# A change to a kernel

A Trainium2 kernel in raw Bass. Each change is traced through the code before it is run; then its result is given, and at the end why.

## The inputs

The reference program's inputs, by name, type and shape:

~~~text
x: float32 [6250, 256]
src: int32 [100000]
dst: int32 [100000]
L0_gnn_Wq: float32 [256, 256]
L0_gnn_bq: float32 [256]
L0_gnn_Wk: float32 [256, 256]
L0_gnn_bk: float32 [256]
L0_gnn_Wv: float32 [256, 256]
L0_gnn_bv: float32 [256]
L0_gnn_Wo: float32 [256, 256]
L0_gnn_bo: float32 [256]
L0_gnn_W1: float32 [256, 512]
L0_gnn_b1: float32 [512]
L0_gnn_W2: float32 [512, 256]
L0_gnn_b2: float32 [256]
L0_gnn_bn1_g: float32 [256]
L0_gnn_bn1_b: float32 [256]
L0_gnn_bn2_g: float32 [256]
L0_gnn_bn2_b: float32 [256]
L1_gnn_w1: float32 [256, 512]
L1_gnn_b1: float32 [512]
L1_gnn_eps1: float32 []
L1_gnn_w2: float32 [512, 512]
L1_gnn_b2: float32 [512]
L1_gnn_eps2: float32 []
L1_gnn_w3: float32 [512, 256]
L1_gnn_b3: float32 [256]
L1_gnn_eps3: float32 []
~~~

## The kernel

This version passes the check below. Parts that the changes do not touch are left out, as marked.

~~~python
import concourse.bass as bass
from concourse import mybir
from contextlib import ExitStack
import itertools
from collections import namedtuple
F32 = mybir.dt.float32
F32R = mybir.dt.float32r
BF16 = mybir.dt.bfloat16
I32 = mybir.dt.int32
ALU = mybir.AluOpType
ACT = mybir.ActivationFunctionType
AX = mybir.AxisListType
N = 6250
E = 100000
D = 256
# ... lines 16 to 19 left out
P = 128
NB = 125
BLOCKS = N // NB
PAIRS = BLOCKS // 2
# ... lines 24 to 26 left out
T = 17
# ... lines 28 to 42 left out
ROWS = CAP // ROW
FAR = 1.0e6
OV = 32
CHUNK = NB
CHUNKS_G = 5
# ... lines 48 to 53 left out
PIECE = 4
HIGH = -4096
WAIT_REGISTERS = itertools.count()
def wait_apart(engine, sem, value, least):
    if not isinstance(value, int):
        held = engine.alloc_register(f"wait_value{next(WAIT_REGISTERS)}")
        engine.reg_mov(held, value)
        value = engine.snap(held, min_val=1, max_val=1 << 20)
    engine.wait_ge(sem, least)
    engine.wait_ge(sem, value)
class InOrder:
    def __init__(self, engine, sem):
        self.engine, self.sem, self.n = engine, sem, 0
    def step(self, instruction):
        self.n += 1
        instruction.then_inc(self.sem, 1)
        self.engine.wait_ge(self.sem, self.n)
    def restart(self):
        if self.n:
            self.engine.sem_clear(self.sem)
        self.n = 0
def build(nc, x, src, dst, Wq, bq, Wk, bk, Wv, bv, Wo, bo, W1, b1, W2, b2, g1, be1, g2, be2,
# ... lines 76 to 82 stand in the diff
    pairs = nc.dram_tensor("pair_records", (E // ROW + ROWS, 2 * ROW), F32).ap()
    adjacency = nc.dram_tensor("adjacency", (DENSE, P, BLOCKS * NB), BF16).ap()
    spare = nc.dram_tensor("spare", (16, P), F32).ap()
    spare_rows = iter(range(16))
    with ExitStack() as ctx:
# ... lines 88 to 124 stand in the diff
        wo_sb = early_sb("wo_sb", [P, 2, D])
        wf1_sb = early_sb("wf1_sb", [P, 2, DFF])
        wf2_sb = early_sb("wf2_sb", [P, 4, D])
        def phase_semaphores(phase):
            taken = []
            def clear():
                nc.clear_and_free_semaphores(taken)
                nc.all_engine_barrier()
            def sem(name):
                taken.append(nc.alloc_semaphore(name))
                return taken[-1]
            phase.callback(clear)
            return sem
        def first_store(engine, stored):
            n = next(spare_rows)
            engine.dma_start(spare[n:n + 1, :], identity[0:1, :]).then_inc(stored, 16)
        def block_rows(table, b):
            return table[bass.ds(b * NB, NB), :]
        def node_columns(k, b):
            return hT[:, k, bass.ds(b * NB, NB)]
# ... lines 145 to 164 left out
            def piece(at, n):
                return arena[0:EP, at:at + n]
# ... lines 167 to 459 left out
            def pair(name):
                return [sem(f"{name}{s}") for s in range(2)]
            def tiles(name, shape):
                return [phase.enter_context(nc.sbuf_tensor(f"{name}{s}", shape, F32)) for s in range(2)]
            x_loaded, x_used = pair("x_loaded"), pair("x_used")
            var_ready, std_ready = sem("var_ready"), sem("std_ready")
# ... lines 466 to 468 left out
            x_sb, norm, row = tiles("x_sb", [NB, D]), tiles("norm", [NB, D]), tiles("row", [NB, TW])
            hTs, qk = tiles("hTs", [P, 2, NB]), tiles("qk", [NB, 2 * D])
            six, two = tiles("six", [NB, 6]), tiles("two", [NB, 2])
            std, head_sum = tiles("std", [NB, 1]), tiles("head_sum", [NB, HEADS])
# ... lines 473 to 475 left out
            def _(sp):
                with sp.Fori(0, PAIRS) as i:
                    for s in range(2):
                        sp.wait_ge(x_used[s], i + 1)
                        sp.dma_start(x_sb[s][:, :], block_rows(x, 2 * i + s)).then_inc(x_loaded[s], 16)
# ... lines 481 to 555 left out
        with ExitStack() as phase:
            sem = phase_semaphores(phase)
            def pair(name):
                return [sem(f"a_{name}{s}") for s in range(2)]
            def tiles(name, shape, dt=F32):
                return [phase.enter_context(nc.sbuf_tensor(f"a_{name}{s}", shape, dt)) for s in range(2)]
# ... lines 562 to 568 left out
            node_ready, spread_ready, shifted_ready, weights_ready = (pair("node_ready"), pair("spread_ready"), pair("shifted_ready"),
# ... lines 570 to 574 left out
# ... lines 575 to 580 stand in the diff
            biasT, scanned = tiles("biasT", [HEADS, P]), tiles("scanned", [HEADS, P + 1])
            ends, ends_parts = tiles("ends", [P, T, HEADS]), tiles("ends_parts", [P, 3, T, HEADS + 1], BF16)
# ... lines 583 to 594 left out
            CHUNKS = [(c, min(c + 4, T)) for c in range(0, T, 4)]
# ... lines 596 to 604 left out
            def counters(engine, name):
                regs = [engine.alloc_register(f"{name}{s}") for s in range(2)]
                for r in regs:
                    engine.reg_mov(r, 0)
                return regs
            def count_of(engine, reg):
                return engine.snap(reg, min_val=0, max_val=MOST)
# ... lines 612 to 1046 left out
        with ExitStack() as phase:
            sem = phase_semaphores(phase)
            def pair(name):
                return [sem(f"f_{name}{s}") for s in range(2)]
# ... lines 1051 to 1097 left out
                def rectify(s, i):
                    act.wait_ge(up_ready[s], i + 1)
                    for m in range(4):
                        act.activation(hidden[s][:, m, :], up_ps[s][m // 2][:, (m % 2) * NU:(m % 2 + 1) * NU], ACT.Relu,
                                       bias=b1T[:, m:m + 1]).then_inc(hidden_ready[s], 1)
# ... lines 1103 to 1107 left out
            def _(pe):
# ... lines 1109 to 1124 left out
                with pe.Fori(0, UNIT_PAIRS) as i:
                    up(1, i)
                    down(0, i)
# ... lines 1128 to 1250 stand in the diff
                def pair(name):
                    return [sem(f"l{n}_{name}{s}") for s in range(2)]
                def tiles(name, shape, dt=F32, count=2):
# ... lines 1254 to 1261 stand in the diff
                rows_loaded = [sem(f"l{n}_rows_loaded{r}") for r in range(2)]
                rows_cut, rows_higher, rows_lower = sem(f"l{n}_rows_cut"), sem(f"l{n}_rows_higher"), sem(f"l{n}_rows_lower")
                own_loaded, own_used = pair("own_loaded"), pair("own_used")
                onehot_ready, sums_ready, sums_read, z_ready = (pair("onehot_ready"), pair("sums_ready"), pair("sums_read"),
# ... lines 1266 to 1269 left out
                dve_order = sem(f"dve_order{6 + n}")
# ... lines 1271 to 1280 stand in the diff
                hiddenT = [piece(P, 2036 + s * 500, 4 * NB).rearrange("p (k n) -> p k n", n=NB) for s in range(2)]
                x1_sb = tiles("x1_sb", [NB, D]) if last_layer else None
# ... lines 1283 to 1301 stand in the diff
                            if 0 <= b - lag < BLOCKS:
                                stage(place(b - lag, j))
# ... lines 1304 to 1320 left out
                def counters(engine, name):
                    regs = [engine.alloc_register(f"{name}{n}_{t}") for t in range(2)]
# ... lines 1323 to 1328 stand in the diff
                    return engine.snap(reg, min_val=0, max_val=E)
                @block.sync
                def _(sp):
                    rounds, few = counters(sp, "sp_r"), counters(sp, "sp_f")
                    def load_weights():
# ... lines 1334 to 1344 left out
                    def load_records(k):
# ... lines 1346 to 1349 left out
                        with sp.Fori(lo, hi, RE) as at:
                            sp.wait_ge(round_gathered[k.t], count_of(sp, rounds[k.t]) + 1)
                            sp.dma_start(record[k.t][:, :, :].rearrange("p j c -> p (j c)"),
                                         edges[bass.ds(at, RE), :].rearrange("(p j) c -> p (j c)", j=T)).then_inc(record_loaded[k.t], 16)
                            sp.reg_add(rounds[k.t], rounds[k.t], 1)
                    def load_own(k):
                        sp.wait_ge(own_used[k.s], k.i + 1)
                        sp.dma_start(own[k.s][:, :], block_rows(table, k.b)).then_inc(own_loaded[k.s], 16)
                        if last_layer:
                            sp.wait_ge(x1_used[k.s], k.i + 1)
                            sp.dma_start(x1_sb[k.s][:, :], block_rows(x1, k.b)).then_inc(x1_loaded[k.s], 16)
                    def load_rows():
                        load_weights()
                        for m, (h0, h1) in enumerate(PIECES):
                            if m >= 2:
                                sp.wait_ge(rows_lower, m - 1)
# ... lines 1366 to 1375 stand in the diff
                            before = few_of(pool, few[k.t])
# ... lines 1377 to 1382 left out
                    def gather(k):
                        if k.dense:
                            gather_few(k)
# ... lines 1386 to 1410 stand in the diff
                            dve.wait_ge(rows_loaded[m % 2], (m // 2 + 1) * 32)
# ... lines 1412 to 1417 left out
                            dve.tensor_tensor(rows_sb[:, h0:h1, D:2 * D], taken[m % 2][:, 0:h1 - h0, :], cut[:, 0:h1 - h0, :],
                                              ALU.subtract).then_inc(rows_lower, 1)
# ... lines 1420 to 1423 left out
                    def onehot_few(k):
                        lo, hi = edge_range(dve, k)
                        with dve.Fori(lo, hi, OV) as at:
# ... lines 1427 to 1431 left out
                            dve.tensor_scalar(few_onehot[k.t][:, :], column[0:OV, 0:NB], few_relative[k.t][:, :], None,
                                              ALU.is_equal).then_inc(few_ready[k.t], 1)
                            dve.reg_add(few[k.t], few[k.t], 1)
                            order.restart()
                    def onehots(k):
# ... lines 1437 to 1440 left out
                        with dve.Fori(lo, hi, RE) as at:
                            before = count_of(dve, rounds[k.t])
# ... lines 1443 to 1466 stand in the diff
                            dve.wait_ge(stored[s], (k.i + 1) * 16)
                            order.step(dve.tensor_tensor(result[s][:, :], z[s][:, :], x1_sb[s][:, :], ALU.add))
                            dve.sem_inc(result_ready[s], 1)
                            dve.sem_inc(x1_used[s], 1)
                        else:
                            dve.sem_inc(z_ready[s], 1)
                        order.restart()
                    over_steps(dve, [(onehots, 0), (finish, 1)], split_rows)
                @block.scalar
                def _(act):
                    for s in range(2):
                        act.sem_inc(result_ready[s], 1)
# ... lines 1479 to 1481 left out
                    def mark_rows():
                        for m, (h0, h1) in enumerate(PIECES):
                            act.wait_ge(rows_cut, m + 1)
                            act.activation(rows_sb[:, h0:h1, 0:D], cut[:, 0:h1 - h0, :], ACT.Copy).then_inc(rows_higher, 1)
# ... lines 1486 to 1496 left out
                    def cast_first(k):
                        if k.dense:
                            for r in range(RING):
                                cast_part(k.u, r)
                            for r in range(RING):
                                load_part(k.u, RING + r)
# ... lines 1503 to 1513 left out
                    def rectify(k):
                        act.wait_ge(hidden_product[k.s], k.i + 1)
                        for m in range(4):
                            act.activation(hiddenT[k.s][:, m, :], hidden_ps[k.s][:, m * NB:(m + 1) * NB], ACT.Relu,
                                           bias=c1T[:, m:m + 1]).then_inc(hidden_ready[k.s], 1)
                    def store(k):
                        s = k.s
                        if not last_layer:
                            act.wait_ge(product[s], k.i + 1)
                            act.wait_ge(stored[s], (k.i + 1) * 16)
                            act.activation(result[s][:, :], product_ps[s][0:NB, 0:width], ACT.Copy).then_inc(result_ready[s], 1)
                        act.wait_ge(result_ready[s], k.i + 2)
# ... lines 1526 to 1532 stand in the diff
                        over_steps(act, [(cast_second, 0), (cast_first, -1), (store, 1)])
                    for s in range(2):
# ... lines 1535 to 1543 stand in the diff
# ... lines 1544 to 1546 left out
# ... lines 1547 to 1556 stand in the diff
# ... lines 1557 to 1563 left out
                            with pe.Fori(lo, hi, OV) as at:
# ... lines 1565 to 1567 left out
                                pe.matmul(total, few_onehot[k.t][:, :], few_rows[k.t][:, :], start=False, stop=False,
# ... lines 1569 to 1587 stand in the diff
# ... lines 1588 to 1609 left out
        def wide_layer(n, table, w):
            k_tiles = w // P
            with ExitStack() as phase:
                sem = phase_semaphores(phase)
                def pair(name):
                    return [sem(f"l{n}_{name}{s}") for s in range(2)]
                def tiles(name, shape):
                    return [phase.enter_context(nc.sbuf_tensor(f"l{n}_{name}{s}", shape, F32)) for s in range(2)]
                QUARTERS = [(0, 4), (4, 8), (8, 12), (12, T)]
                NQ = len(QUARTERS)
                record_loaded, round_gathered, quarters_used = pair("record_loaded"), pair("round_gathered"), pair("quarters_used")
                rows_gathered = [[sem(f"l{n}_rows_gathered{s}_{q}") for q in range(NQ)] for s in range(2)]
                onehot_ready, sums_ready, sums_read, z_ready = (pair("onehot_ready"), pair("sums_ready"), pair("sums_read"),
                                                                pair("z_ready"))
                own_loaded, own_used, sum_turned, zT_ready = pair("own_loaded"), pair("own_used"), pair("sum_turned"), pair("zT_ready")
                product, result_ready, stored = pair("product"), pair("result_ready"), pair("stored")
                dve_order = sem(f"dve_order{6 + n}")
                own, z = tiles("own", [NB, w]), tiles("z", [NB, w])
                zT = tiles("zT", [P, k_tiles, NB])
                result = tiles("result", [NB, D])
# ... lines 1630 to 1637 stand in the diff
                        for stage, lag in stages:
                            if 0 <= b - lag < BLOCKS:
                                stage((b - lag) % 2, j + (b - lag) // 2)
# ... lines 1641 to 1652 left out
                def counters(engine, name):
                    regs = [engine.alloc_register(f"{name}{n}_{s}") for s in range(2)]
                    for r in regs:
                        engine.reg_mov(r, 0)
                    return regs
                def count_of(engine, reg):
                    return engine.snap(reg, min_val=0, max_val=4 * BLOCKS)
# ... lines 1660 to 1751 left out
                def _(pe):
# ... lines 1753 to 1782 left out
                    def down(s, i):
# ... lines 1784 to 1787 left out
# ... lines 1788 to 1793 stand in the diff
        'L0_gnn_W1', 'L0_gnn_b1', 'L0_gnn_W2', 'L0_gnn_b2', 'L0_gnn_bn1_g', 'L0_gnn_bn1_b', 'L0_gnn_bn2_g', 'L0_gnn_bn2_b',
        'L1_gnn_w1', 'L1_gnn_b1', 'L1_gnn_eps1', 'L1_gnn_w2', 'L1_gnn_b2', 'L1_gnn_eps2', 'L1_gnn_w3', 'L1_gnn_b3', 'L1_gnn_eps3']
def kernel(**inputs):
# ... lines 1797 to 1801 left out
    for name in _INS:
# ... lines 1803 to 1806 left out
        args.append(nc.dram_tensor(f"in_{name}", a.shape, mybir.dt.from_np(a.dtype), kind="ExternalInput").ap())
# ... lines 1808 to 1811 left out
~~~

## The check

Each version is built for the chip and then run in the instruction-level simulator with its race detector on. The run must end, and the outputs must be finite and agree with the reference within bounds. A version can fail by a data race, a semaphore race, a deadlock, NaN or inf, wrong values, a read of memory that it has not written, or a refusal by the build. The simulator fills memory that was never written with NaN and refuses most reads of bytes that still belong to an earlier tile.

## Change 1, to the kernel above

~~~diff
--- before.py
+++ after.py
@@ -76,7 +76,7 @@
           w1, c1, eps1, w2, c2, eps2, w3, c3, eps3, out):
     edges = nc.dram_tensor("edge_records", (E + RE, REC), I32).ap()
     table0 = nc.dram_tensor("table0", (N, TW), F32).ap()
-    table1 = nc.dram_tensor("table1", (N, D), F32).ap()
+    table1 = nc.dram_tensor("table1", (N, 2 * D), F32R).ap()
     table2 = nc.dram_tensor("table2", (N, HID), F32).ap()
     table3 = nc.dram_tensor("table3", (N, D), F32).ap()
     x1 = nc.dram_tensor("x1", (N, D), F32).ap()
@@ -88,37 +88,37 @@
         def sb(name, shape, dt=F32):
             return ctx.enter_context(nc.sbuf_tensor(name, shape, dt))
         banks = [ctx.enter_context(nc.psum_tensor(f"bank{n}", [P, 512], F32)) for n in range(8)]
-        arena = sb("arena", [P, 2 * N])
+        columns = ctx.enter_context(ExitStack())
+        arena = columns.enter_context(nc.sbuf_tensor("arena", [P, 2 * N], F32, side="right"))
         hT = arena[:, :].rearrange("p (k n) -> p k n", k=2)
-        onehot = [sb(f"onehot{s}", [P, T, NB]) for s in range(2)]
         record = [sb(f"record{s}", [P, T, REC], I32) for s in range(2)]
         relative = [sb(f"relative{s}", [P, T]) for s in range(2)]
         identity = sb("identity", [P, P])
-        identity_bf = sb("identity_bf", [P, P], BF16)
         column = sb("column", [P, P])
         minus_base = sb("minus_base", [P, BLOCKS])
         zeros = sb("zeros", [P, 512], BF16)
-        end_mask = sb("end_mask", [P, T])
         eps_ln = sb("eps_ln", [P, 1])
         eps_bn = sb("eps_bn", [P, 1])
         first_edge = sb("first_edge", [1, BLOCKS + 1], I32)
         dense_ends = sb("dense_ends", [1, 2, BLOCKS], I32)
-        code_base = sb("code_base", [CHUNK, CHUNKS_G])
-        group_rows = sb("group_rows", [P, CHUNKS_G, ROWS], I32)
         moments = sb("moments", [P, 2, 2])
         gain = sb("gain", [P, 2])
         shift = sb("shift", [P, 2])
         spread = sb("spread", [P, 2])
-        boT = sb("boT", [P, 2])
-        b1T = sb("b1T", [P, 4])
         b2T = sb("b2T", [P, 2])
         bnT = sb("bnT", [P, 4, 2])
         c1T = sb("c1T", [P, 4])
         one_eps = sb("one_eps", [P, 3])
+        stats = sb("stats", [P, 2, BLOCKS, 6])
         early = ctx.enter_context(ExitStack())
         def early_sb(name, shape, dt=F32):
             return early.enter_context(nc.sbuf_tensor(name, shape, dt))
-        stats = early_sb("stats", [P, 2, BLOCKS, 6])
+        identity_bf = early_sb("identity_bf", [P, P], BF16)
+        end_mask = early_sb("end_mask", [P, T])
+        code_base = early_sb("code_base", [CHUNK, CHUNKS_G])
+        group_rows = early_sb("group_rows", [P, CHUNKS_G, ROWS], I32)
+        boT = early_sb("boT", [P, 2])
+        b1T = early_sb("b1T", [P, 4])
         scores = early_sb("scores", [NB, BLOCKS, HEADS])
         wqkv_sb = early_sb("wqkv_sb", [P, 2, 3 * D])
         bqkv_sb = early_sb("bqkv_sb", [NB, 3 * D])
@@ -575,6 +575,7 @@
             tables_ready = sem("tables_ready")
             dve_order = sem("dve_order3")
             gathered0 = [t[:, :] for t in tiles("gathered", [P, T * TW])]
+            onehot = tiles("onehot", [P, T, NB])
             onehot_bf, onehotT = tiles("onehot_bf", [P, T, P], BF16), tiles("onehotT", [NB, T, P], BF16)
             last_flag, reset, data = tiles("last_flag", [P, T]), tiles("reset", [P, HEADS, T]), tiles("data", [P, HEADS, T])
             local, bias = tiles("local", [P, HEADS, T]), tiles("bias", [P, HEADS])
@@ -1128,123 +1129,152 @@
                     up(0, i + 1)
                     down(1, i)
                 down(0, UNIT_PAIRS)
+        early.close()
+        first_rows = ctx.enter_context(ExitStack())
+        rows_first = first_rows.enter_context(nc.sbuf_tensor("rows_first", [NB, BLOCKS, 2 * D], F32R))
+        Place = namedtuple("Place", "b s i dense t u")
         with ExitStack() as phase:
             sem = phase_semaphores(phase)
             def pair(name):
                 return [sem(f"g_{name}{s}") for s in range(2)]
-            def tiles(name, shape):
-                return [phase.enter_context(nc.sbuf_tensor(f"g_{name}{s}", shape, F32)) for s in range(2)]
-            variance_ready, spread_ready = sem("g_variance"), sem("g_spread")
-            x_loaded, x_used, normed, turned = pair("x_loaded"), pair("x_used"), pair("normed"), pair("turned")
-            var_ready, std_ready = pair("var_ready"), pair("std_ready")
-            x1_ready, x1_stored, centred, h_ready, h_stored = (pair("x1_ready"), pair("x1_stored"), pair("centred"),
-                                                               pair("h_ready"), pair("h_stored"))
+            def tiles(name, shape, count=2):
+                return [phase.enter_context(nc.sbuf_tensor(f"g_{name}{s}", shape, F32)) for s in range(count)]
+            variance_ready, spread_ready, affine_ready = sem("g_variance"), sem("g_spread"), sem("g_affine")
+            x_loaded = [sem(f"g_x_loaded{u}") for u in range(4)]
+            normed, turned, stats_ready, std_ready = pair("normed"), pair("turned"), pair("stats_ready"), pair("std_ready")
+            x1_ready, centred = pair("x1_ready"), pair("centred")
+            x1_stored = [sem(f"g_x1_stored{u}") for u in range(4)]
+            h_ready, upper_cut, upper_ready, lower_ready = pair("h_ready"), pair("upper_cut"), pair("upper_ready"), pair("lower_ready")
+            rows_stored = sem("g_rows_stored")
             dve_order = sem("dve_order5")
-            x_sb, yT, x1_sb, norm, h_sb = (tiles("x_sb", [NB, D]), tiles("yT", [P, 2, NB]), tiles("x1_sb", [NB, D]),
-                                           tiles("norm", [NB, D]), tiles("h_sb", [NB, D]))
+            x_sb = tiles("x_sb", [NB, D], 4)
+            yT, x1_sb, norm, h_sb, upper = (tiles("yT", [P, 2, NB]), tiles("x1_sb", [NB, D], 4), tiles("norm", [NB, D]),
+                                            tiles("h_sb", [NB, D]), tiles("upper", [NB, D]))
             six, two, std = tiles("six", [NB, 6]), tiles("two", [NB, 2]), tiles("std", [NB, 1])
             y_ps = banks[0:2]
             block = phase.enter_context(nc.Block())
+            HEAD = 8
+            def place(b, j=0):
+                return Place(j * 4 + b, b % 2, j * 2 + b // 2, None, b % 4, j + b // 4)
+            def over_steps(engine, stages):
+                def step(b, j=0):
+                    for stage, lag in stages:
+                        if 0 <= b - lag < BLOCKS:
+                            stage(place(b - lag, j))
+                for b in range(HEAD):
+                    step(b)
+                with engine.Fori(0, (BLOCKS - HEAD) // 4) as j:
+                    for b in range(HEAD, HEAD + 4):
+                        step(b, j)
+                for b in range(BLOCKS - (BLOCKS - HEAD) % 4, BLOCKS + 7):
+                    step(b)
             @block.sync
             def _(sp):
-                with sp.Fori(0, PAIRS) as i:
-                    for s in range(2):
-                        sp.wait_ge(x_used[s], i + 1)
-                        sp.dma_start(x_sb[s][:, :], block_rows(x, 2 * i + s)).then_inc(x_loaded[s], 16)
+                def load_x(k):
+                    if not isinstance(k.b, int) or k.b >= 4:
+                        sp.wait_ge(turned[k.s], k.i)
+                    sp.dma_start(x_sb[k.t][:, :], block_rows(x, k.b)).then_inc(x_loaded[k.t], 16)
+                over_steps(sp, [(load_x, 0)])
+            @block.scalar
+            def _(act):
+                for s in range(2):
+                    act.sem_inc(x1_ready[s], 1)
+                    act.sem_inc(h_ready[s], 1)
+                    act.sem_inc(upper_ready[s], 1)
+                act.wait_ge(variance_ready, 1)
+                act.activation(spread[:, :], moments[:, :, 1], ACT.Sqrt, bias=eps_bn[:, :]).then_inc(spread_ready, 1)
+                act.wait_ge(affine_ready, 1)
+                def affine(k):
+                    act.wait_ge(turned[k.s], k.i + 1)
+                    for m in range(2):
+                        last = act.activation(yT[k.s][:, m, :], node_columns(m, k.b), ACT.Identity, bias=shift[:, m:m + 1],
+                                              scale=gain[:, m:m + 1])
+                    last.then_inc(normed[k.s], 1)
+                def keep_x1(k):
+                    act.wait_ge(turned[k.s], k.i + 2)
+                    act.wait_ge(x1_stored[k.t], (k.u + 1) * 16)
+                    if not isinstance(k.b, int) or k.b >= 4:
+                        act.wait_ge(centred[k.s], k.i)
+                    act.activation(x1_sb[k.t][:, :], y_ps[k.s][0:NB, 0:D], ACT.Copy).then_inc(x1_ready[k.s], 1)
+                def deviation(k):
+                    act.wait_ge(stats_ready[k.s], k.i + 1)
+                    act.wait_ge(centred[k.s], k.i + 1)
+                    act.activation(std[k.s][:, :], two[k.s][:, 1:2], ACT.Sqrt, bias=eps_ln[0:NB, :]).then_inc(std_ready[k.s], 1)
+                def rectify(k):
+                    act.wait_ge(centred[k.s], k.i + 2)
+                    act.wait_ge(lower_ready[k.s], k.i + 1)
+                    act.activation(h_sb[k.s][:, :], norm[k.s][:, :], ACT.Relu).then_inc(h_ready[k.s], 1)
+                def keep_upper(k):
+                    act.wait_ge(upper_cut[k.s], k.i + 1)
+                    act.activation(rows_first[:, bass.ds(k.b, 1), 0:D].rearrange("p o c -> p (o c)"), upper[k.s][:, :],
+                                   ACT.Copy).then_inc(upper_ready[k.s], 1)
+                over_steps(act, [(affine, 0), (keep_x1, 1), (deviation, 2), (rectify, 4), (keep_upper, 6)])
+            @block.tensor
+            def _(pe):
+                for s in range(2):
+                    pe.sem_inc(turned[s], 1)
+                def turn_and_add(k):
+                    pe.wait_ge(normed[k.s], k.i + 1)
+                    pe.wait_ge(x_loaded[k.t], k.u * 16 + 16)
+                    pe.wait_ge(x1_ready[k.s], k.i + 1)
+                    for m in range(2):
+                        pe.matmul(y_ps[k.s][0:NB, m * P:(m + 1) * P], yT[k.s][:, m, :], identity[:, :], start=True, stop=False)
+                        last = pe.matmul(y_ps[k.s][0:NB, m * P:(m + 1) * P], identity[0:NB, 0:NB], x_sb[k.t][:, m * P:(m + 1) * P],
+                                         start=False, stop=True)
+                    last.then_inc(turned[k.s], 1)
+                over_steps(pe, [(turn_and_add, 0)])
             @block.vector
             def _(dve):
                 order = InOrder(dve, dve_order)
                 norm_affine(dve, order, 1, UNITS, variance_ready, spread_ready)
+                dve.sem_inc(affine_ready, 1)
+                for s in range(2):
+                    dve.sem_inc(centred[s], 1)
+                    dve.sem_inc(lower_ready[s], 1)
                 order.restart()
-                for s in range(2):
-                    dve.sem_inc(x_used[s], 1)
-                    dve.sem_inc(std_ready[s], 1)
-                def affine(s, i):
-                    for m in range(2):
-                        order.step(dve.tensor_scalar(yT[s][:, m, :], node_columns(m, 2 * i + s), gain[:, m:m + 1], shift[:, m:m + 1],
-                                                     ALU.mult, ALU.add))
-                    dve.sem_inc(normed[s], 1)
+                def spread_of(k):
+                    dve.wait_ge(x1_ready[k.s], k.i + 2)
+                    order.step(dve.bn_stats(six[k.s][:, :], x1_sb[k.t][:, :]))
+                    order.step(dve.bn_aggr(two[k.s][:, :], six[k.s][:, :]))
+                    dve.sem_inc(stats_ready[k.s], 1)
+                def centre(k):
+                    dve.wait_ge(std_ready[k.s], k.i + 1)
+                    dve.wait_ge(h_ready[k.s], k.i + 1)
+                    order.step(dve.reciprocal(std[k.s][:, :], std[k.s][:, :]))
+                    order.step(dve.tensor_scalar(norm[k.s][:, :], x1_sb[k.t][:, :], two[k.s][:, 0:1], std[k.s][:, 0:1],
+                                                 ALU.subtract, ALU.mult))
+                    dve.sem_inc(centred[k.s], 1)
+                def split(k):
+                    dve.wait_ge(h_ready[k.s], k.i + 2)
+                    dve.wait_ge(upper_ready[k.s], k.i + 1)
+                    order.step(dve.tensor_scalar(upper[k.s][:, :].bitcast(I32), h_sb[k.s][:, :].bitcast(I32), HIGH, None,
+                                                 ALU.bitwise_and))
+                    dve.sem_inc(upper_cut[k.s], 1)
+                    dve.tensor_tensor(rows_first[:, bass.ds(k.b, 1), D:2 * D].rearrange("p o c -> p (o c)"), h_sb[k.s][:, :],
+                                      upper[k.s][:, :], ALU.subtract).then_inc(lower_ready[k.s], 1)
                     order.restart()
-                def residual(s, i):
-                    dve.wait_ge(turned[s], i + 1)
-                    dve.wait_ge(x_loaded[s], (i + 1) * 16)
-                    dve.wait_ge(x1_stored[s], (i + 1) * 16)
-                    order.step(dve.tensor_tensor(x1_sb[s][:, :], y_ps[s][0:NB, 0:D], x_sb[s][:, :], ALU.add))
-                    dve.sem_inc(x1_ready[s], 1)
-                    dve.sem_inc(x_used[s], 1)
-                    order.step(dve.bn_stats(six[s][:, :], x1_sb[s][:, :]))
-                    order.step(dve.bn_aggr(two[s][:, :], six[s][:, :]))
-                    dve.sem_inc(var_ready[s], 1)
-                    order.restart()
-                def centre(s, i):
-                    dve.wait_ge(std_ready[s], i + 2)
-                    dve.wait_ge(h_ready[s], i + 1)
-                    order.step(dve.reciprocal(std[s][:, :], std[s][:, :]))
-                    order.step(dve.tensor_scalar(norm[s][:, :], x1_sb[s][:, :], two[s][:, 0:1], std[s][:, 0:1],
-                                                 ALU.subtract, ALU.mult))
-                    dve.sem_inc(centred[s], 1)
-                    order.restart()
-                affine(0, 0)
-                affine(1, 0)
-                residual(0, 0)
-                with dve.Fori(0, PAIRS - 1) as i:
-                    residual(1, i)
-                    affine(0, i + 1)
-                    centre(0, i)
-                    affine(1, i + 1)
-                    residual(0, i + 1)
-                    centre(1, i)
-                residual(1, PAIRS - 1)
-                centre(0, PAIRS - 1)
-                centre(1, PAIRS - 1)
-            @block.scalar
-            def _(act):
-                for s in range(2):
-                    act.sem_inc(h_ready[s], 1)
-                act.wait_ge(variance_ready, 1)
-                act.activation(spread[:, :], moments[:, :, 1], ACT.Sqrt, bias=eps_bn[:, :]).then_inc(spread_ready, 1)
-                def deviation(s, i):
-                    act.wait_ge(var_ready[s], i + 1)
-                    act.activation(std[s][:, :], two[s][:, 1:2], ACT.Sqrt, bias=eps_ln[0:NB, :]).then_inc(std_ready[s], 1)
-                def rectify(s, i):
-                    act.wait_ge(centred[s], i + 1)
-                    act.wait_ge(h_stored[s], (i + 1) * 16)
-                    act.activation(h_sb[s][:, :], norm[s][:, :], ACT.Relu).then_inc(h_ready[s], 1)
-                deviation(0, 0)
-                with act.Fori(0, PAIRS - 1) as i:
-                    deviation(1, i)
-                    rectify(0, i)
-                    deviation(0, i + 1)
-                    rectify(1, i)
-                deviation(1, PAIRS - 1)
-                rectify(0, PAIRS - 1)
-                rectify(1, PAIRS - 1)
+                over_steps(dve, [(spread_of, 2), (centre, 3), (split, 5)])
             @block.gpsimd
             def _(pool):
-                for s in range(2):
-                    first_store(pool, x1_stored[s])
-                    first_store(pool, h_stored[s])
-                with pool.Fori(0, PAIRS) as i:
-                    for s in range(2):
-                        wait_apart(pool, x1_ready[s], i + 1, 1)
-                        pool.dma_start(block_rows(x1, 2 * i + s), x1_sb[s][:, :]).then_inc(x1_stored[s], 16)
-                        wait_apart(pool, h_ready[s], i + 2, 1)
-                        pool.dma_start(block_rows(table1, 2 * i + s), h_sb[s][:, :]).then_inc(h_stored[s], 16)
-                for s in range(2):
-                    pool.wait_ge(x1_stored[s], 16 * (PAIRS + 1))
-                    pool.wait_ge(h_stored[s], 16 * (PAIRS + 1))
-            @block.tensor
-            def _(pe):
-                with pe.Fori(0, PAIRS) as i:
-                    for s in range(2):
-                        pe.wait_ge(normed[s], i + 1)
-                        for m in range(2):
-                            last = pe.transpose(y_ps[s][0:NB, m * P:(m + 1) * P], yT[s][:, m, :], identity[:, :])
-                        last.then_inc(turned[s], 1)
-        early.close()
-        Place = namedtuple("Place", "b s i dense t u")
+                for u in range(4):
+                    first_store(pool, x1_stored[u])
+                def store_x1(k):
+                    wait_apart(pool, x1_ready[k.s], k.i + 2, 2)
+                    pool.dma_start(block_rows(x1, k.b), x1_sb[k.t][:, :]).then_inc(x1_stored[k.t], 16)
+                def store_rows(k):
+                    wait_apart(pool, upper_ready[k.s], k.i + 2, 2)
+                    wait_apart(pool, lower_ready[k.s], k.i + 2, 2)
+                    pool.dma_start(block_rows(table1, k.b), rows_first[:, bass.ds(k.b, 1), :].rearrange("p o c -> p (o c)")).then_inc(rows_stored, 16)
+                over_steps(pool, [(store_x1, 1), (store_rows, 6)])
+                for u in range(4):
+                    pool.wait_ge(x1_stored[u], 16 * (1 + (BLOCKS - u + 3) // 4))
+                pool.wait_ge(rows_stored, 16 * BLOCKS)
+        columns.close()
         def mixed_layer(n, table):
             last_layer = n == 2
+            halves = not last_layer
+            row_width = 2 * D if halves else D
+            kind = F32R if halves else F32
             k_tiles = D // P
             with ExitStack() as phase:
                 sem = phase_semaphores(phase)
@@ -1254,8 +1284,10 @@
                     return [phase.enter_context(nc.sbuf_tensor(f"l{n}_{name}{s}", shape, dt)) for s in range(count)]
                 QUARTERS = [(0, 4), (4, 8), (8, 12), (12, T)]
                 NQ = len(QUARTERS)
-                record_loaded, round_gathered, quarters_used = pair("record_loaded"), pair("round_gathered"), pair("quarters_used")
-                rows_gathered = [[sem(f"l{n}_rows_gathered{t}_{q}") for q in range(NQ)] for t in range(2)]
+                record_loaded, round_gathered = pair("record_loaded"), pair("round_gathered")
+                GATHERS = 1 if halves else 2
+                quarters_used = [sem(f"l{n}_quarters_used{g}") for g in range(GATHERS)]
+                rows_gathered = [[sem(f"l{n}_rows_gathered{g}_{q}") for q in range(NQ)] for g in range(GATHERS)]
                 part_loaded = [sem(f"l{n}_part_loaded{r}") for r in range(RING)]
                 part_cast = [sem(f"l{n}_part_cast{r}") for r in range(RING)]
                 part_used = [sem(f"l{n}_part_used{r}") for r in range(RING)]
@@ -1271,10 +1303,11 @@
                 few_loaded, few_gathered, few_ready, few_used = (pair("few_loaded"), pair("few_gathered"), pair("few_ready"),
                                                                  pair("few_used"))
                 few_record, few_relative = tiles("few_record", [OV, REC], I32), tiles("few_relative", [OV, 1])
-                few_onehot, few_rows = tiles("few_onehot", [OV, NB]), tiles("few_rows", [OV, D])
+                few_onehot, few_rows = tiles("few_onehot", [OV, NB], kind), tiles("few_rows", [OV, row_width], kind)
                 width = HID if n == 0 else D
+                work = phase.enter_context(nc.sbuf_tensor(f"l{n}_work", [P, 3036 + 2 * D], F32))
                 def piece(rows, at, n):
-                    return arena[0:rows, 2 * T * D + at:2 * T * D + at + n]
+                    return work[0:rows, at:at + n]
                 z = [piece(NB, s * D, D) for s in range(2)]
                 result = [piece(NB, 2 * D + s * HID, width) for s in range(2)]
                 zT = [piece(P, 1536 + s * 250, 2 * NB).rearrange("p (k n) -> p k n", n=NB) for s in range(2)]
@@ -1283,19 +1316,21 @@
                 weights_loaded = sem(f"l{n}_weights_loaded")
                 w1_sb, w2_sb = ((tiles("w1_sb", [P, 2, HID], F32, 1)[0], tiles("w2_sb", [P, 4, HID], F32, 1)[0]) if n == 0 else (None, None))
                 c3_sb = tiles("c3_sb", [NB, D], F32, 1)[0] if last_layer else None
-                own = tiles("own", [NB, D])
+                own = None if halves else tiles("own", [NB, D])
+                lower = [piece(NB, 3036 + s * D, D) for s in range(2)]
                 packed = tiles("packed", [P, PART, NB], BF16, RING)
                 part = tiles("part", [P, PART, NB], F32R, RING)
-                rows_sb = phase.enter_context(nc.sbuf_tensor(f"l{n}_rows", [NB, BLOCKS, 2 * D], F32R))
+                rows_sb = rows_first if halves else phase.enter_context(nc.sbuf_tensor(f"l{n}_rows", [NB, BLOCKS, 2 * D], F32R))
                 PIECES = [(h, min(h + PIECE, BLOCKS)) for h in range(0, BLOCKS, PIECE)]
-                taken = [arena[0:NB, 2 * T * D + r * PIECE * D:2 * T * D + (r + 1) * PIECE * D].rearrange("p (h c) -> p h c", c=D) for r in range(2)]
-                cut = arena[0:NB, 2 * T * D + 2 * PIECE * D:2 * T * D + 3 * PIECE * D].rearrange("p (h c) -> p h c", c=D)
-                gathered = [arena[:, t * T * D:(t + 1) * T * D].rearrange("p (j c) -> p j c", c=D) for t in range(2)]
+                taken = [piece(NB, r * PIECE * D, PIECE * D).rearrange("p (h c) -> p h c", c=D) for r in range(2)]
+                cut = piece(NB, 2 * PIECE * D, PIECE * D).rearrange("p (h c) -> p h c", c=D)
+                gathered = tiles("gathered", [P, T, row_width], kind, GATHERS)
+                onehot = tiles("onehot", [P, T, NB], kind)
                 sum_ps, turn_ps, product_ps, hidden_ps = banks[0:2], banks[2:4], banks[4:6], banks[6:8]
                 target = table2 if n == 0 else out
                 def place(b, j):
-                    u = b // 2
-                    return Place(j * 4 + b, b % 2, j * 2 + u, b % 2 == 1, u % 2, j * 2 + u)
+                    u, odd = b // 2, 1 - b % 2 if halves else b % 2
+                    return Place(j * 4 + 2 * u + odd, b % 2, j * 2 + u, odd == 1, u % 2, j * 2 + u)
                 def over_steps(engine, stages, after_first=None):
                     def step(b, j=0):
                         for stage, lag in stages:
@@ -1323,6 +1358,8 @@
                     for r in regs:
                         engine.reg_mov(r, 0)
                     return regs
+                def buffer_of(k):
+                    return 0 if halves else k.t
                 def count_of(engine, reg):
                     return engine.snap(reg, min_val=0, max_val=4 * BLOCKS)
                 def few_of(engine, reg):
@@ -1366,10 +1403,13 @@
                             for p0, p1 in ((0, 112), (112, NB)):
                                 sp.dma_start(taken[m % 2][p0:p1, 0:h1 - h0, :],
                                              table[h0 * NB:h1 * NB, :].rearrange("(h p) c -> p h c", p=NB)[p0:p1, :, :]).then_inc(rows_loaded[m % 2], 16)
-                    over_steps(sp, [(load_records, 0), (load_own, 1)], load_rows)
+                    if halves:
+                        over_steps(sp, [(load_records, 0)], load_weights)
+                    else:
+                        over_steps(sp, [(load_records, 0), (load_own, 1)], load_rows)
                 @block.gpsimd
                 def _(pool):
-                    rounds, few = counters(pool, "pool_r"), counters(pool, "pool_f")
+                    rounds, few, filled = counters(pool, "pool_r"), counters(pool, "pool_f"), counters(pool, "pool_g")
                     def gather_few(k):
                         lo, hi = edge_range(pool, k)
                         with pool.Fori(lo, hi, OV) as at:
@@ -1386,25 +1426,28 @@
                             return
                         lo, hi = edge_range(pool, k)
                         with pool.Fori(lo, hi, RE) as at:
-                            before = count_of(pool, rounds[k.t])
-                            wait_apart(pool, record_loaded[k.t], before * 16 + 16, 16)
+                            g = buffer_of(k)
+                            wait_apart(pool, record_loaded[k.t], count_of(pool, rounds[k.t]) * 16 + 16, 16)
+                            before = count_of(pool, filled[g])
                             for q, (j0, j1) in enumerate(QUARTERS):
-                                wait_apart(pool, quarters_used[k.t], before * NQ + q + 1, 1)
+                                wait_apart(pool, quarters_used[g], before * NQ + q + 1, 1)
                                 for j in range(j0, j1):
                                     pool.indirect_dma_start(
-                                        out=gathered[k.t][:, j, :], out_offset=None, in_=table,
+                                        out=gathered[g][:, j, :], out_offset=None, in_=table,
                                         in_offset=bass.IndirectOffsetOnAxis(ap=record[k.t][:, j, 0:1], axis=0),
-                                    ).then_inc(rows_gathered[k.t][q], 16)
+                                    ).then_inc(rows_gathered[g][q], 16)
                             pool.reg_add(rounds[k.t], rounds[k.t], 1)
+                            pool.reg_add(filled[g], filled[g], 1)
                     over_steps(pool, [(gather, 0)])
                 @block.vector
                 def _(dve):
                     order = InOrder(dve, dve_order)
-                    rounds, few = counters(dve, "dve_r"), counters(dve, "dve_f")
+                    rounds, few, used, seen = (counters(dve, "dve_r"), counters(dve, "dve_f"), counters(dve, "dve_g"),
+                                               counters(dve, "dve_s"))
                     for s in range(2):
                         dve.sem_inc(sums_read[s], 1)
-                        dve.sem_inc(own_used[s], 1)
                         if last_layer:
+                            dve.sem_inc(own_used[s], 1)
                             dve.sem_inc(x1_used[s], 1)
                     def split_rows():
                         for m, (h0, h1) in enumerate(PIECES):
@@ -1443,24 +1486,37 @@
                             dve.wait_ge(record_loaded[k.t], before * 16 + 16)
                             order.step(dve.tensor_scalar(relative[k.t][:, :], record[k.t][:, :, 1].bitcast(F32),
                                                          minus_base[:, bass.ds(k.b, 1)], None, ALU.add))
-                            dve.wait_ge(quarters_used[k.t], before * NQ + NQ)
+                            g = buffer_of(k)
+                            dve.wait_ge(quarters_used[g], count_of(dve, seen[k.t]) * NQ + NQ)
                             for j in range(T):
-                                last = dve.tensor_scalar(onehot[k.t][:, j, :], column[:, 0:NB], relative[k.t][:, j:j + 1], None, ALU.is_equal)
+                                last = dve.tensor_scalar(onehot[k.t][:, j, :], column[:, 0:NB], relative[k.t][:, j:j + 1], None,
+                                                         ALU.is_equal)
                             last.then_inc(onehot_ready[k.t], 1)
                             dve.reg_add(rounds[k.t], rounds[k.t], 1)
+                            dve.reg_add(used[g], used[g], 1)
+                            dve.reg_mov(seen[k.t], count_of(dve, used[g]))
                             order.restart()
                     def finish(k):
                         s = k.s
                         dve.wait_ge(sums_ready[s], k.i + 1)
                         if not last_layer:
                             dve.wait_ge(sum_turned[s], k.i + 1)
-                        dve.wait_ge(own_loaded[s], (k.i + 1) * 16)
-                        order.step(dve.scalar_tensor_tensor(z[s][:, :], own[s][:, :], one_eps[0:NB, n:n + 1],
-                                                            sum_ps[s][0:NB, 0:D], ALU.mult, ALU.add))
-                        dve.sem_inc(own_used[s], 1)
-                        if k.dense:
-                            order.step(dve.tensor_tensor(z[s][:, :], z[s][:, :], sum_ps[s][0:NB, D:2 * D], ALU.add))
-                        dve.sem_inc(sums_read[s], 1)
+                        if halves:
+                            mine = rows_sb[:, bass.ds(k.b, 1), :].rearrange("p o c -> p (o c)").bitcast(F32)
+                            dve.scalar_tensor_tensor(z[s][:, :], mine[:, 0:D], one_eps[0:NB, n:n + 1], sum_ps[s][0:NB, 0:D],
+                                                     ALU.mult, ALU.add)
+                            order.step(dve.scalar_tensor_tensor(lower[s][:, :], mine[:, D:2 * D], one_eps[0:NB, n:n + 1],
+                                                                sum_ps[s][0:NB, D:2 * D], ALU.mult, ALU.add))
+                            dve.sem_inc(sums_read[s], 1)
+                            order.step(dve.tensor_tensor(z[s][:, :], z[s][:, :], lower[s][:, :], ALU.add))
+                        else:
+                            dve.wait_ge(own_loaded[s], (k.i + 1) * 16)
+                            order.step(dve.scalar_tensor_tensor(z[s][:, :], own[s][:, :], one_eps[0:NB, n:n + 1],
+                                                                sum_ps[s][0:NB, 0:D], ALU.mult, ALU.add))
+                            dve.sem_inc(own_used[s], 1)
+                            if k.dense:
+                                order.step(dve.tensor_tensor(z[s][:, :], z[s][:, :], sum_ps[s][0:NB, D:2 * D], ALU.add))
+                            dve.sem_inc(sums_read[s], 1)
                         if last_layer:
                             order.step(dve.tensor_tensor(z[s][:, :], z[s][:, :], c3_sb[:, :], ALU.add))
                             dve.wait_ge(x1_loaded[s], (k.i + 1) * 16)
@@ -1526,7 +1582,10 @@
                         act.dma_start(block_rows(target, k.b), result[s][:, :]).then_inc(stored[s], 16)
                     for r in range(RING):
                         load_part(0, r)
-                    mark_rows()
+                    if halves:
+                        cast_first(place(0, 0))
+                    else:
+                        mark_rows()
                     if n == 0:
                         over_steps(act, [(cast_second, 0), (cast_first, -1), (copy_turned, 1), (rectify, 2), (store, 3)])
                     else:
@@ -1535,9 +1594,10 @@
                         act.wait_ge(stored[s], 16 * (PAIRS + 1))
                 @block.tensor
                 def _(pe):
-                    rounds, few = counters(pe, "pe_r"), counters(pe, "pe_f")
+                    rounds, few, emptied = counters(pe, "pe_r"), counters(pe, "pe_f"), counters(pe, "pe_g")
+                    for g in range(GATHERS):
+                        pe.sem_inc(quarters_used[g], NQ)
                     for s in range(2):
-                        pe.sem_inc(quarters_used[s], NQ)
                         pe.sem_inc(round_gathered[s], 1)
                         pe.sem_inc(few_used[s], 1)
                         if not last_layer:
@@ -1547,10 +1607,11 @@
                     def inputs_here():
                         if not last_layer:
                             pe.wait_ge(weights_loaded, 32)
+                            return
                         pe.wait_ge(rows_higher, len(PIECES))
                         pe.wait_ge(rows_lower, len(PIECES))
                     def sums(k):
-                        total = sum_ps[k.s][0:NB, 0:D]
+                        total = sum_ps[k.s][0:NB, 0:row_width]
                         lo, hi = edge_range(pe, k)
                         pe.wait_ge(sums_read[k.s], k.i + 1)
                         if k.dense:
@@ -1569,19 +1630,21 @@
                                           skip_group_check=True).then_inc(few_used[k.t], 1)
                                 pe.reg_add(few[k.t], few[k.t], 1)
                         else:
-                            pe.matmul(total, zeros[:, 0:NB], zeros[:, 0:D], start=True, stop=True)
+                            pe.matmul(total, zeros[:, 0:NB], zeros[:, 0:row_width], start=True, stop=True)
                             with pe.Fori(lo, hi, RE) as at:
-                                before = count_of(pe, rounds[k.t])
-                                pe.wait_ge(onehot_ready[k.t], before + 1)
+                                g = buffer_of(k)
+                                pe.wait_ge(onehot_ready[k.t], count_of(pe, rounds[k.t]) + 1)
+                                before = count_of(pe, emptied[g])
                                 for q, (j0, j1) in enumerate(QUARTERS):
-                                    pe.wait_ge(rows_gathered[k.t][q], (before + 1) * (16 * (j1 - j0)))
+                                    pe.wait_ge(rows_gathered[g][q], (before + 1) * (16 * (j1 - j0)))
                                     for j in range(j0, j1):
-                                        last = pe.matmul(total, onehot[k.t][:, j, :], gathered[k.t][:, j, :], start=False,
+                                        last = pe.matmul(total, onehot[k.t][:, j, :], gathered[g][:, j, :], start=False,
                                                          stop=(j == T - 1), skip_group_check=True)
                                         if j == T - 2:
                                             last.then_inc(round_gathered[k.t], 1)
-                                    last.then_inc(quarters_used[k.t], 1)
+                                    last.then_inc(quarters_used[g], 1)
                                 pe.reg_add(rounds[k.t], rounds[k.t], 1)
+                                pe.reg_add(emptied[g], emptied[g], 1)
                         pe.matmul(sum_ps[k.s][0:NB, 0:2], zeros[:, 0:NB], zeros[:, 0:2], start=False, stop=True,
                                   skip_group_check=True).then_inc(sums_ready[k.s], 1)
                     def turn(k):
@@ -1630,8 +1693,8 @@
                 weights_loaded = sem(f"l{n}_weights_loaded")
                 w3_sb = phase.enter_context(nc.sbuf_tensor(f"l{n}_w3_sb", [P, 4, D], F32))
                 c2_sb = phase.enter_context(nc.sbuf_tensor(f"l{n}_c2_sb", [NB, HID], F32))
-                wide = phase.enter_context(nc.sbuf_tensor(f"l{n}_wide", [P, T * w], F32))
-                gathered = [arena[:, 0:T * w], wide[:, :]]
+                onehot = tiles("onehot", [P, T, NB])
+                gathered = [t[:, :] for t in tiles("gathered", [P, T * w])]
                 sum_ps, turn_ps, product_ps = banks[0:2], banks[2:4], banks[4:6]
                 def over_steps(engine, stages):
                     def step(b, j=0):
@@ -1788,6 +1851,7 @@
                         last.then_inc(product[s], 1)
                     over_steps(pe, [(rounds_of, 0), (turn, 1), (down, 2)])
         mixed_layer(0, table1)
+        first_rows.close()
         wide_layer(1, table2, HID)
         mixed_layer(2, table3)
 _INS = ['x', 'src', 'dst', 'L0_gnn_Wq', 'L0_gnn_bq', 'L0_gnn_Wk', 'L0_gnn_bk', 'L0_gnn_Wv', 'L0_gnn_bv', 'L0_gnn_Wo', 'L0_gnn_bo',
~~~

### Trace

1. The diff, hunk by hunk.
 - `table1` becomes [N, 2*D] F32R.
 - `arena` moves to the right side under `columns`. Global `onehot` goes. `stats` becomes permanent. `identity_bf`, `end_mask`, `code_base`, `group_rows`, `boT`, `b1T` become early.
 - Phase a gets its own `onehot` tiles.
 - Phase g is rewritten: `rows_first` [NB, 50, 512] F32R, four `x_sb` and `x1_sb`, new semaphores, new stages on every engine. `early.close()` moves ahead of it and `columns.close()` follows it.
 - `mixed_layer` gains `halves`, `row_width`, `kind`, `GATHERS`, `work`, `lower`, a new `place`, and `buffer_of`.
 - Sync: with `halves` only `load_weights` is run, not `load_rows`.
 - Pool, Vector and PE: counters per gather buffer. `finish` reads `rows_sb`. Scalar calls `cast_first(place(0, 0))` instead of `mark_rows()`. `inputs_here` returns early.
 - `wide_layer`: own `onehot` and `gathered` tiles. `first_rows.close()` after layer 0.

2. Phase g loop coverage. HEAD is 8, the Fori has (50-8)//4 = 10 trips, covering steps 8 to 47, and the tail is range(48, 57). Lag 6 needs step 55 for block 49, so every stage sees blocks 0 to 49 once. In the loop `place(8 - 6, j)` gives block 4j+2, slot 0, i = 2j+1, consistent.

3. PE and x1 in phase g. `turned` starts at 1. `affine` waits `turned[k.s], k.i + 1`, which means block b-2 has left `yT[s]`. `turn_and_add` waits `x1_ready[k.s], k.i + 1`, so `y_ps[s]` has been copied. Could `start=True` for m=1 harm m=0? The Trainium skill's PSUM page says it clears bits over the bank, not data, and the m=0 group is already complete by then. That closes it.
 `x_sb[t]` for block 4 waits `turned[0] >= 2`: initial 1 plus block 0. Block 10 (i=5) waits 5: initial 1 plus blocks 0, 2, 4, 6. Right.
 `x1_sb[t]` for block 4 waits `x1_stored >= 32` (spare store plus block 0) and `centred[0] >= 2` (initial plus block 0). Right.

4. Vector and Scalar in phase g. `deviation` waits `centred >= i+1`, so the old `std` is done with. `centre` waits `std_ready >= i+1` and `h_ready >= i+1`, so `norm` is free. `rectify` waits `lower_ready >= i+1`, so both Vector reads of `h_sb` are over. `split` waits `upper_ready >= i+1` before rewriting `upper`.
 Is `order` at 0 at the loop edge? Step 7 ends with `split(2)` and its `order.restart()`, as does each body step. Closed.

5. Cycle test for phase g. At Scalar step b, `deviation(b-2)` needs Vector step b's `spread_of(b-2)`, which needs `keep_x1(b-2)` from Scalar step b-1. Vector step b-1 needs `std_ready` of b-4, `h_ready` of b-6 and `upper_ready` of b-8, all from Scalar step b-2. No cycle. `keep_x1(b-1)` needs the Pool store of b-5, whose predecessor `store_rows(b-11)` needs only Scalar step b-5. Closed.
 Final counts: (50-u+3)//4 gives 13, 13, 12, 12 blocks for u = 0 to 3, matching. `rows_stored` reaches 800.

6. F32R in DMA. The Trainium skill's DMA page says an F32R destination always casts, and a cast needs SWDGE. `store_rows` and the gathers are on `pool`. The Sync load of `table` into `taken` belongs to `load_rows`, which is now run only in the last layer, from F32 `table3`. Closed.

7. Memory. Layer 0 drops arena (50000 B) and adds `gathered` 34816 and `work` 14192. `few_rows` grows 2048, `own` drops 2048, `stats` adds 2400, some small tiles leave. Net growth is below 1.5 KB; RING and PART are left out, so the total cannot be formed. Phase g holds 102400 + 50000 + about 17 KB plus constants, which fits in 208 KiB. In `work`, `hiddenT` ends at 3036 and `lower` at 3548 = 3036 + 512. `cut` ends at 3072, overlapping `lower` only in the last layer, where `lower` is not written.

8. Layer 0 order. `place(0,0)` with `halves` gives block 1, dense, s=0; `place(1,0)` gives block 0, sparse, s=1. `cast_first` has lag -1, so the first dense block needs a call before step 0, and `cast_first(place(0, 0))` makes it.

9. Gather counters. PE starts `quarters_used[0]` at 4. Pool round 0 waits 1 to 4 and round 1 waits 5 to 8, after PE's four increments. Vector waits `seen[k.t]*NQ + NQ` before rewriting `onehot[k.t]`; `seen` is the total of rounds after the last use of that t, so PE has then finished with it. Closed.

10. Who still uses the row-loading semaphores in layer 0? `split_rows` keeps, as its first statement shown in the loop, `dve.wait_ge(rows_loaded[m % 2], (m // 2 + 1) * 32)`. The only printed increments of `rows_loaded` are the `sp.dma_start(taken[m % 2]...)` lines in `load_rows`. With `halves`, Sync runs `over_steps(sp, [(load_records, 0)], load_weights)`, so for n = 0 `rows_loaded[0]` stays 0.

11. Is `split_rows` still called in layer 0? Vector's last line is `over_steps(dve, [(onehots, 0), (finish, 1)], split_rows)`. It lies between the hunk ending at old line 1466 and the one starting at 1526, so it is unchanged and has no `halves` condition. The body of `over_steps` that calls `after_first` is partly left out, but it is unchanged, and the earlier layer 0 depended on it to fill the rows. Sync also relies on it for the weights.
 So for m = 0 Vector waits `rows_loaded[0] >= 32` for ever.

12. Could anything release it? `mark_rows` is also skipped on Scalar, so the copy behind `rows_higher` is not made either. Downstream, `finish` never proceeds for all blocks, `sums_read` stops at its early values, PE blocks in `sums`, and Scalar waits for results. The final block barrier cannot be met.

13. Weighing. Phase g closes on every count, its riskiest access being the four-deep `x1_sb` rewrite, guarded by `x1_stored` and `centred`. No operand refusal or race is visible before layer 0. The certain fault is the Vector wait on `rows_loaded`, whose producer was removed for layer 0 while the consumer stayed. The forecast is a hang in layer 0.

Verdict before the run: it deadlocks (chance of passing: 4 in 100).

### Result

The version deadlocked.

~~~text
DeadlockException: Deadlock detected!
simulate(): machine quiescent with 7 timeline(s) still parked — deadlock:
  The program has branches, so an instruction said to be still to come may never run.
  Core 0: DVE is stuck at I-14802 (TensorScalarPtr, kernel.py:1458): l0_rows_loaded0 (Sem118) is 0 and must be >= 32. Nothing found on this core adds to it under that name.
  Core 0: ACT is stuck at I-15896 (Activation, kernel.py:1568): l0_sum_turned0 (Sem139) is 1 and must be >= 2. PE I-16535 (Matmult, kernel.py:1653) would add 1, but comes 23 instructions after I-24437, where PE is stuck; 6 more instructions would add to it.
  Core 0: PE is stuck at I-24437 (FusedRegOps, just before kernel.py:1641): l0_onehot_ready0 (Sem127) is 0 and must be >= 1. DVE I-14947 (TensorScalarPtr, kernel.py:1492) would add 1, but comes 79 instructions after I-14802, where DVE is stuck; 3 more instructions would add to it.
  Core 0: SP is stuck at I-24201 (FusedRegOps, just before kernel.py:1389): l0_round_gathered0 (Sem102) is 1 and must be >= 2. PE I-16526 (Matmult, kernel.py:1641) would add 1, but comes 17 instructions after I-24437, where PE is stuck; 3 more instructions would add to it.
  Core 0: PL is stuck at I-13820 (RegisterMove, just before kernel.py:1435): l0_quarters_used0 (Sem104) is 4 and must be >= 5. PE I-16509 (Matmult, kernel.py:1641) would add 1, but comes 4 instructions after I-24437, where PE is stuck; 27 more instructions would add to it.
~~~

## Trying a fix

Steps 10 and 11 of the trace found this fault: Vector's `split_rows` waits for `l0_rows_loaded0` to reach 32, and it stays 0 because only `load_rows`, skipped under `halves`, adds to it. The ACT, PE, SP and PL waits follow from it. Vector must skip `split_rows` too.

~~~diff
--- before.py
+++ after.py
@@ -1528,5 +1528,5 @@
                             dve.sem_inc(z_ready[s], 1)
                         order.restart()
-                    over_steps(dve, [(onehots, 0), (finish, 1)], split_rows)
+                    over_steps(dve, [(onehots, 0), (finish, 1)], None if halves else split_rows)
                 @block.scalar
                 def _(act):
~~~

In layer 0 the rows already stand in `rows_first`, so Vector needs no splitting, and `None` is the default that Pool's call already uses. The last layer keeps all three parts of its row loading. No space is added. The risk is a second fault hidden until now, in the shared gather buffer, the `seen` counters or the new `finish`; their counts agree as printed, so a pass is likelier than not. Chance of passing: 77 in 100.

The patched version passed the check.

The pass confirms that the orphaned wait was the fault and that the rest of layer 0, with its shared gather buffer, counters and new `finish`, runs to the end with right values in the simulator; the patched version was not run on a chip. The patch cures the fault and gives up nothing of the change: `None if halves else split_rows` adds no wait. No other printed place needs mending.

## Why change 1 failed

A wait whose increments never come cannot pass; that rule is in the code and the message. The passing kernel was protected because Sync's `load_rows`, Scalar's `mark_rows` and Vector's `split_rows` ran together in every mixed layer. A chip would be expected to hang too: the Trainium skill's page on debugging hangs lists unsatisfiable semaphore waits as a cause.

The trace in hindsight. The trace's forecast was right, and steps 10 and 11 decided it.

Step 7 is false in "overlapping `lower` only in the last layer". Both views exist in layer 0 as well, sharing floats 3036 to 3071 (36), and step 11 itself keeps `split_rows` there. It did no harm: in the failing version Vector stops first, and in the patched version layer 0 skips `split_rows`.

Step 12 puts PE in `sums` correctly but points at `sums_read`. PE was stuck on `l0_onehot_ready0`, 0 against 1, and Scalar on `l0_sum_turned0`, 1 against 2.

Step 11 rested on the partly left-out body of `over_steps`; the message settles that the call is made. Step 7's space total stayed open; the build settles it. The patched version's pass supports the phase g closings in the simulator.

To carry over. When a change makes a load stage conditional on a flag, list every engine's stage that waits on its semaphores and check that each is skipped under the same flag or gets its increments from elsewhere. Here Sync, Scalar and PE were switched over and Vector was not.
